# A change to a kernel

A Trainium2 kernel in Tile. Each change is traced through the code before it is run; then its result is given, and at the end why.

## The inputs

From the reference program:

~~~python
kernel_name = 'mk_flamingo_gated_d4_seqx_r4_4b5ea9'
~~~

The reference program's inputs, by name, type and shape:

~~~text
x: float32 [4, 512, 256]
ctx_1024: float32 [4, 64, 256]
mask_BxS_ff1: float32 [4, 512]
mask_BxS2_ik0: int32 [4, 64]
g_xattn: float32 [4]
g_ffn: float32 [4]
L0_xattn_Wf: float32 [256, 256]
L0_xattn_Wh: float32 [256, 256]
L0_xattn_b_att: float32 [256]
L0_xattn_v: float32 [256]
L0_xattn_W_ih0: float32 [1024, 512]
L0_xattn_W_hh0: float32 [1024, 256]
L0_xattn_b_ih0: float32 [1024]
L0_xattn_b_hh0: float32 [1024]
L0_xattn_W_ih1: float32 [1024, 256]
L0_xattn_W_hh1: float32 [1024, 256]
L0_xattn_b_ih1: float32 [1024]
L0_xattn_b_hh1: float32 [1024]
L0_ffn_w1: float32 [8, 256, 1024]
L0_ffn_b1: float32 [8, 1024]
L0_ffn_w2: float32 [8, 1024, 256]
L0_ffn_b2: float32 [8, 256]
L0_ffn_wr: float32 [256, 8]
L0_ffn_br: float32 [8]
L1_xattn_Wq_c: float32 [256, 256]
L1_xattn_bq_c: float32 [256]
L1_xattn_Wk_s: float32 [256, 256]
L1_xattn_bk_s: float32 [256]
L1_xattn_Wv_s: float32 [256, 256]
L1_xattn_bv_s: float32 [256]
L1_xattn_Wq_s: float32 [256, 256]
L1_xattn_bq_s: float32 [256]
L1_xattn_Wk_c: float32 [256, 256]
L1_xattn_bk_c: float32 [256]
L1_xattn_Wv_c: float32 [256, 256]
L1_xattn_bv_c: float32 [256]
L1_xattn_Wg: float32 [256, 512]
L1_xattn_bg: float32 [256]
L1_ffn_router_w: float32 [256, 8]
L1_ffn_w1: float32 [8, 256, 512]
L1_ffn_w3: float32 [8, 256, 512]
L1_ffn_w2: float32 [8, 512, 256]
L2_xattn_Ws: float32 [256, 256]
L2_xattn_W: float32 [256, 256]
L2_xattn_w: float32 [256, 1]
L2_xattn_b: float32 [1, 256]
L2_xattn_Wcw: float32 [1, 256]
L2_xattn_bcw: float32 [1]
L2_xattn_Wcb: float32 [1, 256]
L2_xattn_bcb: float32 [1]
L2_ffn_Wr: float32 [256, 8]
L2_ffn_br: float32 [8]
L2_ffn_W1: float32 [8, 256, 1024]
L2_ffn_b1: float32 [8, 1024]
L2_ffn_W2: float32 [8, 1024, 256]
L2_ffn_b2: float32 [8, 256]
L3_xattn_Wq: float32 [1024, 256]
L3_xattn_Wk: float32 [1024, 256]
L3_xattn_Wv: float32 [1024, 256]
L3_xattn_Wo: float32 [256, 1024]
L3_xattn_bo: float32 [256]
L3_ffn_rhs: float32 [256, 256]
~~~

## The kernel

This version passes the check below. Parts that the changes do not touch are left out, as marked.

~~~python
from collections import deque
from contextlib import ExitStack
import numpy as np
import concourse.bass as bass
import concourse.tile as tile
from concourse import bass_isa, mybir
from concourse._compat import with_exitstack
from concourse.bass import ds, ts
from concourse.masks import make_identity
FP = mybir.dt.float32
BF = mybir.dt.bfloat16
I32 = mybir.dt.int32
AF = mybir.ActivationFunctionType
ALU = mybir.AluOpType
AX = mybir.AxisListType
PSUM = bass.MemoryType.PSUM
P = 128
NB, S, D = 4, 512, 256
SC = 64
# ... lines 20 to 24 left out
KD = D // P
NE = 8
# ... lines 27 to 29 left out
class Net:
    def __init__(self, ctx, tc, a):
        self.tc, self.nc, self.a = tc, tc.nc, a
        nc = self.nc
        keep = ctx.enter_context(tc.tile_pool(name="keep", bufs=1))
# ... lines 35 to 39 left out
        self.ident = keep.tile([P, P], FP, name="ident")
        make_identity(nc, self.ident)
# ... lines 42 to 47 left out
        nc.scalar.activation(self.gate, graw, AF.Tanh)
        self.before = keep.tile([P, NE, NE], FP, name="before")
# ... lines 50 to 54 left out
        self.weights = ctx.enter_context(tc.tile_pool(name="weights", bufs=3))
        self.ready = {part: deque() for part in ("up", "down")}
        self.coming = {part: deque() for part in ("up", "down")}
        self.expect(0, NBLK)
    def expect(self, layer, times):
        for part in self.coming.values():
            part.extend((layer, e) for _ in range(times) for e in range(NE))
    def context(self):
        nc = self.nc
        self.ctxT = self.keep.tile([P, KD, NB * SC], FP, name="ctxT")
        with self.tc.tile_pool(name="ctxp", bufs=1) as pool, self.tc.tile_pool(
            name="ctxps", bufs=2, space=PSUM
        ) as psp:
            c = pool.tile([P, 2, D], FP, name="c")
            nc.sync.dma_start(c, self.a["ctx"].rearrange("(h p) d -> p h d", p=P))
            for k in range(KD):
                ps = psp.tile([P, 2, P], FP, name="ps")
                for h in range(2):
                    nc.tensor.transpose(ps[:, h, :], c[:, h, ts(k, P)], self.ident)
                nc.vector.tensor_copy(self.ctxT[:, k, :], ps.rearrange("p h s -> p (h s)"))
    def fetch(self, part=None):
        nc, a = self.nc, self.a
        for part in (part,) if part else ("up", "down"):
            if not self.coming[part]:
                continue
            layer, e = self.coming[part].popleft()
            if part == "down":
                w = self.weights.tile([P, F_MOE[layer] // P, D], FP, name=f"down_{layer}_{e}", tag="down")
                nc.sync.dma_start(w, a[f"L{layer}_w2"][e])
            else:
                w = self.weights.tile([P, 2048], FP, name=f"up_{layer}_{e}", tag="up")
                w = w.rearrange("p (k f) -> p k f", k=KD)
                nc.sync.dma_start(w, a[f"L{layer}_w1"][e])
            self.ready[part].append((layer, e, w))
    def take(self, part, layer, e):
        got = self.ready[part].popleft()
        assert got[:2] == (layer, e)
        return got[2]
def mm(nc, out, pairs):
    pairs = list(pairs)
    for i, (l, r) in enumerate(pairs):
        nc.tensor.matmul(out, lhsT=l, rhs=r, start=i == 0, stop=i == len(pairs) - 1)
# ... lines 97 to 101 left out
class Later:
    ENGINES = ("PE", "ACT", "DVE", "POOL", "SP")
    KINDS = ("soon", "chain", "bulk", "down")
    LAG = {"PE": 0, "ACT": 1, "DVE": 1, "POOL": 2, "SP": 4}
    BUFFERS = {"up": 2, "down": 2, "xn": 2, "g2": 1, "h": 2, "block": 2}
    def __init__(self, net):
        self.net = net
# ... lines 109 to 113 left out
    def add(self, engine, fn, after=(), cost=1.0, kind="bulk", takes=(), frees=()):
# ... lines 115 to 166 left out
def lstm(net):
    tc, nc, a = net.tc, net.nc, net.a
    with ExitStack() as st:
# ... lines 170 to 185 left out
        with tc.tile_pool(name="l_set", bufs=1) as pool, tc.tile_pool(
            name="l_setps", bufs=2, space=PSUM
        ) as psp:
# ... lines 189 to 208 left out
            net.fetch()
            net.fetch()
# ... lines 211 to 232 left out
            for gc in range(8):
                nc.vector.tensor_scalar_mul(diag[:, gc, :], net.ident, bsum[:, gc : gc + 1])
# ... lines 235 to 239 left out
            for c in range(2):
                ps = psp.tile([P, 512], FP, name="ps")
                mm(nc, ps[:, :256], ((wf[:, k, c, :], net.ctxT[:, k, :]) for k in range(KD)))
# ... lines 243 to 246 left out
            for pr in range(2):
                for q in range(4):
                    ps = psp.tile([P, 256], FP, name="ps")
                    mm(nc, ps, [
                        (net.ctxT[:, k, ts(pr, P)], wia[:, k, ts(q, 256)]) for k in range(KD)
                    ] + [(ones, diag[:, :, ts(q, 32)])])
                    nc.scalar.copy(fw[:, pr, ts(q, 256)], ps)
# ... lines 254 to 259 left out
        ctx = dict(
            one=st.enter_context(tc.tile_pool(name="l_one", bufs=1)),
            two=st.enter_context(tc.tile_pool(name="l_two", bufs=2)),
            step=st.enter_context(tc.tile_pool(name="l_step", bufs=2)),
            ps=st.enter_context(tc.tile_pool(name="l_ps", bufs=1, space=PSUM)),
            up=st.enter_context(tc.tile_pool(name="l_up", bufs=2, space=PSUM)),
            down=st.enter_context(tc.tile_pool(name="l_down", bufs=2, space=PSUM)),
        )
        recurrence(net, w, ctx)
def recurrence(net, w, pools):
    nc = net.nc
    one, two, psp = pools["one"], pools["two"], pools["ps"]
    later = Later(net)
    moe0 = load_moe0(net, one)
    ps = {
        "a": psp.tile([P, 64], FP, name="psa"),
        "f": psp.tile([P, 256], FP, name="psf"),
        "r": [psp.tile([P, SC], FP, name=f"psr{p}") for p in range(2)],
    }
# ... lines 279 to 289 left out
    for t in range(S):
# ... lines 291 to 294 left out
        if v == 0:
            n = t // TB
            assert n < 3 or all(x["at"] for x in used[n - 3])
            hb = two.tile([P, 2, TB, NB], FP, name="hb", bufs=3)
            cb = two.tile([P, 2, TB, NB], FP, name="cb", bufs=3)
# ... lines 300 to 306 left out
def norm_x(net, later, w, pools, xb, i):
    nc = net.nc
    dst = xb[i] = pools["two"].tile([P, KD, NB, P], FP, name="xb")
    w.setdefault("_xb", {})
    for b in range(NB):
        j = b * TPB + i
        box = {}
        def normal(j=j, box=box):
            box["xn"] = pools["two"].tile([P, D], FP, name="xn")
            yield nc.gpsimd.tensor_scalar(
                box["xn"], net.xtok[:, j, :], w["mv"][:, j, 0:1], w["rstd"][:, j : j + 1],
                ALU.subtract, ALU.mult,
            )
        def turn(box=box):
            box["ps"] = pools["up"].tile([P, KD, P], FP, name="ps_xt", tag="up")
            for k in range(KD):
                yield nc.tensor.transpose(box["ps"][:, k, :], box["xn"][:, ts(k, P)], net.ident)
        def out(b=b, box=box):
            yield nc.scalar.copy(dst[:, :, b, :], box["ps"])
        n = later.add("POOL", normal, kind="soon", takes=["xn"])
        t = later.add("PE", turn, [n], kind="soon", takes=["up"], frees=[("xn", n)])
        w["_xb"][i] = later.add("ACT", out, [t], kind="soon", frees=[("up", t)])
def gates_of_block(net, later, w, pools, xb, ge, n):
    nc = net.nc
    i, off = n // 4, 32 * (n % 4)
    for half in range(2):
# ... lines 333 to 338 left out
                        box["ps"] = pools["up"].tile([P, 2, 256], FP, name="ps_ge", tag="up")
# ... lines 340 to 349 left out
        def out(half=half, box=box):
            if half == 0:
                ge[n] = pools["two"].tile([P, 1024], FP, name="ge")
            yield nc.scalar.copy(
# ... lines 354 to 356 left out
def gates_of_x(net, out, ge, t):
    sel = net.ident.rearrange("p (b t) -> p b t", b=NB)[:, :, t % 32]
# ... lines 359 to 375 left out
def block_tasks(net, later, w, m, pools, n, hb, cb):
    nc, a = net.nc, net.a
    one, two, up, down = pools["one"], pools["two"], pools["up"], pools["down"]
    box = {}
    add = later.add
    def chain(*a, **k):
        return later.add(*a, kind="chain", **k)
    def load():
        box["xh"] = two.tile([P, 2, D], FP, name="xh")
# ... lines 385 to 390 left out
    for gp in range(4):
# ... lines 392 to 397 left out
                        cell["ps"] = up.tile([P, 2, 256], FP, name="ps_c", tag="up")
# ... lines 399 to 404 left out
        def act(gp=gp, cell=cell):
            if gp == 0:
                box["g"] = one.tile([P, 8, 256], FP, name="g2")
            for gc in (2 * gp, 2 * gp + 1):
                yield nc.scalar.activation(
                    box["g"][:, gc, :], cell["ps"][:, gc % 2, :], AF.Tanh,
                    bias=w["b1"][:, gc : gc + 1], scale=0.5 if gp == 2 else 0.25,
# ... lines 412 to 414 left out
    def cell_state():
        g, gp = box["g"], nc.gpsimd
        yield gp.tensor_scalar(g[:, 0:2], g[:, 0:2], 1.0, 2.0, ALU.add, ALU.mult)
# ... lines 418 to 422 left out
    def act():
        g = box["g"]
        yield nc.scalar.activation(g[:, 4:6], g[:, 0:2], AF.Tanh, scale=0.25)
# ... lines 426 to 437 left out
    for p in range(2):
        cell = {}
        def turn(p=p, cell=cell):
            cell["ps"] = up.tile([P, 2, P], FP, name="ps_ht", tag="up")
            for c in range(2):
                yield nc.tensor.transpose(
                    cell["ps"][:, c, :], box["g"][:, c, ts(p, P)], net.ident
                )
        def put(c, p=p, cell=cell):
            xq = box["xh"][:, p, :].rearrange("p (q c r) -> p c q r", q=4, c=2)[:, c]
            yield nc.vector.scalar_tensor_tensor(
                xq, cell["ps"][:, c, :].rearrange("p (q r) -> p q r", q=4), w["gate"][:, 0:1], xq,
                ALU.mult, ALU.add,
            )
        def total(p=p):
            if p == 0:
                box["st"] = two.tile([P, 2, 6], FP, name="st")
                box["mv"] = two.tile([P, 2, 2], FP, name="mv2")
            yield nc.vector.bn_stats(box["st"][:, p, :], box["xh"][:, p, :])
            yield nc.vector.bn_aggr(box["mv"][:, p, :], box["st"][:, p, :])
        t = chain("PE", turn, hs, takes=["up"], frees=[("g2", acts[0])] if p else [])
# ... lines 459 to 461 left out
    def root():
        box["rs"] = two.tile([P, 2], FP, name="rs")
# ... lines 464 to 468 left out
    for p in range(2):
        cell = {}
        def normal(p=p, cell=cell):
            cell["xn"] = two.tile([P, D], FP, name="xn")
            yield nc.gpsimd.tensor_scalar(
                cell["xn"], box["xh"][:, p, :], box["mv"][:, p, 0:1], box["rs"][:, p : p + 1],
                ALU.subtract, ALU.mult,
            )
        def turn(cell=cell):
            cell["ps"] = up.tile([P, KD, P], FP, name="ps_xt", tag="up")
            for k in range(KD):
                yield nc.tensor.transpose(cell["ps"][:, k, :], cell["xn"][:, ts(k, P)], net.ident)
        def out(p=p, cell=cell):
            if p == 0:
                box["x"] = two.tile([P, KD, 256], FP, name="xm")
            yield nc.scalar.copy(box["x"][:, :, ts(p, P)], cell["ps"])
        k = chain("POOL", normal, [r], takes=["xn"])
        t = chain("PE", turn, [k], takes=["up"], frees=[("xn", k)])
# ... lines 487 to 496 left out
    def tile(name, *shape):
        box[name] = two.tile([P, *shape], FP, name=f"r_{name}")
        return box[name]
    v, N2 = nc.vector, (2, NE)
    steps = [
        lambda: v.tensor_add(tile("lg", *N2), box["pr"], bc(m["br"], 1, 2)),
        lambda: v.tensor_reduce(tile("mx", 2), box["lg"], AX.X, ALU.max),
# ... lines 504 to 509 left out
        lambda: v.tensor_reduce(tile("rank", *N2), box["over"], AX.X, ALU.add),
        lambda: v.scalar_tensor_tensor(tile("two", *N2), box["rank"], 1.5, box["e"], ALU.is_lt, ALU.mult),
        lambda: v.tensor_reduce(tile("den", 2), box["two"], AX.X, ALU.add),
        lambda: v.reciprocal(box["den"], box["den"]),
        lambda: v.scalar_tensor_tensor(box["two"], box["rank"], 0.5, box["e"], ALU.is_lt, ALU.mult),
        lambda: v.tensor_mul(tile("comb", *N2), box["two"], bc(box["den"], 2, NE)),
# ... lines 516 to 522 left out
    def turn():
        box["pc"] = up.tile([NE, 2, P], FP, name="ps_ct", tag="up")
        for p in range(2):
            yield nc.tensor.transpose(box["pc"][:, p, :], box["comb"][:, p, :], net.ident)
    def out():
        box["cT"] = two.tile([NE, 256], FP, name="cT")
        yield nc.scalar.copy(box["cT"], box["pc"].rearrange("p b t -> p (b t)"))
    comb = last
    t = chain("PE", turn, [comb], takes=["up"])
    t = chain("ACT", out, [t], 0.6, frees=[("up", t)])
    for p in range(2):
        cell = {}
        def prod(p=p, cell=cell):
            cell["ps"] = down.tile([P, D], FP, name="ps_b2", tag="down")
# ... lines 537 to 541 left out
            yield nc.vector.tensor_add(xj, xj, cell["ps"])
        q = chain("PE", prod, [t], takes=["down"])
        chain("DVE", put, [q], frees=[("down", q)])
    def first(e, ex):
        gs = []
        for fp in range(4):
            cell = {}
            def part(f, k, cell=cell):
                if "w" not in ex:
                    ex["w"] = net.take("up", 0, e)
                if not cell:
                    cell["ps"] = up.tile([P, 2, 256], FP, name="ps_up", tag="up")
# ... lines 554 to 557 left out
            def act(fp=fp, cell=cell):
                if fp == 0:
                    ex["h"] = two.tile([P, 8, 256], FP, name="h", tag="h")
# ... lines 561 to 571 left out
    def second(e, ex):
        gs = []
        for p in range(2):
            cell = {}
            def part(f, p=p, cell=cell):
                if "down" not in ex:
                    ex["down"] = net.take("down", 0, e)
                if not cell:
                    cell["ps"] = down.tile([P, D], FP, name="ps_down", tag="down")
                yield nc.tensor.matmul(
                    cell["ps"], lhsT=ex["h"][:, f, ts(p, P)], rhs=ex["down"][:, f, :],
                    start=f == 0, stop=f == 7,
                )
            def put(p=p, cell=cell):
                xj = box["xh"][:, p, :]
                yield nc.vector.scalar_tensor_tensor(
                    xj, cell["ps"], box["comb"][:, p, e : e + 1], xj, ALU.mult, ALU.add
# ... lines 589 to 591 left out
    exs = [{} for _ in range(NE)]
    fetched = w.setdefault("_fetched", {})
    last_put, gelus, takers = None, {}, {}
    for ph in range(NE + 1):
# ... lines 596 to 604 left out
        for i, (parts, put) in enumerate(second(ph - 1, exs[ph - 1]) if ph else []):
            tasks = [
                add(
                    "PE", f, [gelus[ph - 1], fetched.get(("down", n, ph - 1))], kind="down",
                    takes=[] if j else ["down"],
# ... lines 610 to 614 left out
            last_put = add("DVE", put, [last_d, comb], frees=[("down", tasks[0])])
        for part, e, task in (
            ("up", ph, last_u if ph < NE else None), ("down", ph - 1, last_d if ph else None)
        ):
            if task:
                fetched[(part, n + (e + 2) // NE, (e + 2) % NE)] = add(
                    "SP", lambda part=part: net.fetch(part) or (), [task]
# ... lines 622 to 630 left out
def lstm_step(net, sp, ps, w, later, ge, t, h, hnew, cnew, ga, ganext):
# ... lines 632 to 641 left out
    hw = sp.tile([P, 2, 32], FP, name="hw")
# ... lines 643 to 650 left out
    e = sp.tile([P, 2, 2, 2, SC], FP, name="e")
    for p in range(2):
        pin(nc.vector.tensor_add(e[:, p], w["fproj"][:, p], bc(hw[:, :, ts(p, 2)], 3, SC)))
    pin(nc.scalar.activation(e[:, 0], e[:, 0], AF.Tanh))
    for c in range(2):
        pin(nc.scalar.activation(e[:, 1, c], e[:, 1, c], AF.Tanh))
# ... lines 657 to 666 left out
    stat = sp.tile([P, 2, 3], FP, name="stat")
    al = sp.tile([P, 2, SC], FP, name="al")
    alT = sp.tile([P, 2, 32], FP, name="alT")
    alb = sp.tile([P, 2, NB], FP, name="alb")
    for p in range(2):
        pin(nc.vector.tensor_reduce(stat[:, p, 0:1], ps["r"][p], AX.X, ALU.max, negate=True))
# ... lines 673 to 677 left out
    for p in range(2):
        pin(nc.vector.transpose(alT[:, p], al[:, p, 0:32]))
        pin(nc.vector.reciprocal(stat[:, p, 2:3], stat[:, p, 1:2]))
        pin(nc.vector.scalar_tensor_tensor(
            alb[:, p], alT[:, p, 0:NB], stat[:, p, 2:3], w["own"][:, p], ALU.mult, ALU.mult
# ... lines 683 to 690 left out
    gt = sp.tile([P, 8, 32], FP, name="gt")
# ... lines 692 to 694 left out
    pin(nc.scalar.activation(
        ga[:, 0:4].rearrange("p g c b -> p (g c) b"), gt[:, :, 0:NB], AF.Tanh, scale=0.5
    ))
    u = sp.tile([P, 2, 2, NB], FP, name="u")
    pin(nc.vector.scalar_tensor_tensor(
        u.rearrange("p g c b -> p g (c b)"), ga[:, 0:2].rearrange("p g c b -> p g (c b)"), 1.0,
        ga.rearrange("p (s x) c b -> p s x (c b)", x=2)[:, 1:3, 0], ALU.add, ALU.mult,
    ))
    pin(nc.vector.scalar_tensor_tensor(ganext[:, 4], u[:, 1], 0.5, u[:, 0], ALU.mult, ALU.add))
    tcn = sp.tile([P, 2, NB], FP, name="tcn")
    pin(nc.scalar.activation(tcn, ganext[:, 4], AF.Tanh, scale=0.5))
# ... lines 706 to 708 left out
    pin(nc.vector.scalar_tensor_tensor(hnew, ga[:, 3], 1.0, tcn, ALU.add, ALU.mult))
# ... lines 710 to 712 left out
def weave(main, side, ratio):
    due = 0.0
    for _ in main:
# ... lines 716 to 719 left out
    for _ in side:
        pass
def run(pieces):
    for _ in pieces:
        pass
def chain(*gens):
    for g in gens:
        yield from g
# ... lines 728 to 738 left out
class Tail:
    def __init__(self, net, ctx):
        tc = net.tc
        self.net, self.nc = net, Ordered(tc)
        self.norm_pool = ctx.enter_context(tc.tile_pool(name="t_norm", bufs=2))
        self.moe_pool = ctx.enter_context(tc.tile_pool(name="t_moe", bufs=2))
        self.up = ctx.enter_context(tc.tile_pool(name="t_up", bufs=3, space=PSUM))
        self.down = ctx.enter_context(tc.tile_pool(name="t_down", bufs=2, space=PSUM))
        self.side = ctx.enter_context(tc.tile_pool(name="t_side", bufs=2, space=PSUM))
        self.acc = ctx.enter_context(tc.tile_pool(name="t_acc", bufs=1, space=PSUM))
    def ps(self, *shape):
        return self.side.tile(list(shape), FP, name="ps_side", tag="side")
def norm(t, b, out, turned=True):
    net, pool = t.net, t.norm_pool
# ... lines 753 to 763 left out
    for i in range(TPB):
        nc.vector.tensor_scalar(
            xn[:, i, :], net.xtok[:, b * TPB + i, :], mv[:, i, 0:1], rstd[:, i : i + 1],
            ALU.subtract, ALU.mult,
        )
    yield
    if turned:
        xT = out["xT"] = pool.tile([P, KD, S], FP, name="xT", bufs=3)
        for k in range(KD):
            ps = t.ps(P, TPB, P)
            for i in range(TPB):
                nc.tensor.transpose(ps[:, i, :], xn[:, i, ts(k, P)], net.ident)
            src = ps.rearrange("p i t -> p (i t)")
            if k:
                nc.scalar.copy(xT[:, k, :], src)
# ... lines 779 to 791 left out
def ranked(t, layer, m, xT, rank, key):
    net, pool = t.net, t.moe_pool
    nc = t.nc
    ps = t.ps(P, TPB, NE)
    for i in range(TPB):
        mm(nc, ps[:, i, :], ((xT[:, k, ts(i, P)], m["wr"][:, k, :]) for k in range(KD)))
    lg = pool.tile([P, TPB, NE], FP, name="lg")
    if layer == 1:
        nc.vector.tensor_copy(lg, ps)
    else:
        nc.vector.tensor_add(lg, ps, bc(m["br"], 1, TPB))
    yield
    mx = pool.tile([P, TPB], FP, name="mx")
    nc.vector.tensor_reduce(mx, lg, AX.X, ALU.max)
    nc.vector.tensor_sub(key, lg, bc(mx, 2, NE))
    nc.scalar.activation(key, key, AF.Exp)
    yield
    if layer == 2:
        den = pool.tile([P, TPB], FP, name="den")
        nc.vector.tensor_reduce(den, key, AX.X, ALU.add)
        nc.vector.reciprocal(den, den)
        nc.vector.tensor_mul(key, key, bc(den, 2, NE))
    by = lg if layer == 1 else key
    over = pool.tile([P, TPB, NE, NE], FP, name="over", bufs=1)
    same = pool.tile([P, TPB, NE, NE], FP, name="same", bufs=1)
    nc.vector.tensor_tensor(over, bc(by, 2, NE), bc(by, 3, NE), ALU.is_gt)
    nc.vector.tensor_tensor(same, bc(by, 2, NE), bc(by, 3, NE), ALU.is_equal)
    nc.vector.tensor_mul(same, same, bc(net.before, 1, TPB))
    nc.vector.tensor_add(over, over, same)
    nc.vector.tensor_reduce(rank, over, AX.X, ALU.add)
    yield over
def ready_moe(t, m, b, out):
    net, pool = t.net, t.moe_pool
    nc = t.nc
    yield from norm(t, b, out)
    pr = pool.tile([P, TPB, NE], FP, name="pr")
    rank = pool.tile([P, TPB, NE], FP, name="rank")
    over = None
    for over in ranked(t, 2, m, out["xT"], rank, pr):
        yield
    comb = out["comb"] = pool.tile([P, TPB, NE], FP, name="comb")
    nc.vector.tensor_mul(over, over, bc(pr, 2, NE))
    nc.vector.tensor_reduce(comb, over, AX.X, ALU.add)
    nc.vector.tensor_add(comb, comb, pr)
    nc.vector.tensor_single_scalar(comb, comb, 0.8, ALU.is_lt)
    nc.vector.tensor_single_scalar(rank, rank, 0.5, ALU.is_lt)
    nc.vector.tensor_max(comb, comb, rank)
    nc.vector.tensor_mul(comb, comb, pr)
    nc.vector.tensor_scalar_mul(comb, comb, net.gate[:, 1, 2:3])
    yield
    ps = t.ps(NE, TPB, P)
    for i in range(TPB):
        nc.tensor.transpose(ps[:, i, :], comb[:, i, :], net.ident)
    combT = pool.tile([NE, S], FP, name="combT", bufs=1)
    nc.scalar.copy(combT, ps.rearrange("p i t -> p (i t)"))
    yield
    for h in range(2):
        ps = t.ps(P, 2, D)
        for i in range(2):
            mm(nc, ps[:, i, :], [(combT[:, ts(2 * h + i, P)], m["b2"])])
        xj = net.xtok[:, b * TPB + 2 * h : b * TPB + 2 * h + 2, :]
        nc.vector.tensor_add(xj, xj, ps)
        yield
def moe(t, m, b, got):
    net = t.net
    nc = t.nc
    nfc = F_MOE[2] // P
    for e in range(NE):
        up, down = net.take("up", 2, e), net.take("down", 2, e)
        h = t.hidden.tile([P, nfc, S], FP, name="h2")
        for f in range(nfc):
            ps = t.up.tile([P, S], FP, name="ps_up", tag="up")
            mm(nc, ps, ((up[:, k, ts(f, P)], got["xT"][:, k, :]) for k in range(KD)))
            nc.scalar.activation(h[:, f, :], ps, AF.Relu, bias=m["b1"][:, e, f : f + 1])
            yield
        net.fetch("up")
        for i in range(TPB):
            j = b * TPB + i
            ps = t.down.tile([P, D], FP, name="ps_down", tag="down")
            mm(nc, ps, ((h[:, f, ts(i, P)], down[:, f, :]) for f in range(nfc)))
            nc.vector.scalar_tensor_tensor(
                net.xtok[:, j, :], ps, got["comb"][:, i, e : e + 1], net.xtok[:, j, :],
                ALU.mult, ALU.add,
            )
            yield
        net.fetch("down")
# ... lines 878 to 883 stand in the diff
        self.m, self.pool = m, pool
        self.dram = pool["dram"]
        one = pool["one"]
        ones = one.tile([P, P], FP, name="ones")
        nc.vector.memset(ones, 1.0)
        self.ones, self.upper = ones, one.tile([P, P], FP, name="upper")
        nc.gpsimd.memset(self.upper, 1.0)
        nc.gpsimd.affine_select(
            out=self.upper, in_=self.upper, compare_op=ALU.is_gt, fill=0.0, base=0,
            pattern=[[1, P]], channel_multiplier=-1,
        )
        ps = t.ps(P, P)
        mm(nc, ps, [(ones, self.upper)])
        self.col = one.tile([P, P], FP, name="col")
        nc.vector.tensor_copy(self.col, ps)
        ps = t.ps(P, GJ)
        mm(nc, ps, [(self.upper, ones[:, 0:GJ])])
        self.tok = one.tile([P, GJ], FP, name="tok")
        nc.vector.scalar_tensor_tensor(self.tok, self.col[:, 0:GJ], 128.0, ps, ALU.mult, ALU.add)
def picks(t, pk, g, batches, out):
    net, pool, nc = t.net, t.moe_pool, t.nc
    two = pk.pool["two"]
    rank = two.tile([P, GJ, NE], FP, name="g_rank")
    key = two.tile([P, GJ, NE], FP, name="g_key")
    rows = out["rows"] = pk.dram.tile([GB * S, D], FP, name="rows")
    for n, b in enumerate(batches):
        got = {}
        yield from batches[b]()
        yield from norm(t, b, got)
        nc.sync.dma_start(rows[ts(n, S), :].rearrange("(i p) d -> p i d", p=P), got["xn"])
        here = ts(n, TPB)
        for _ in ranked(t, 1, pk.m, got["xT"], rank[:, here, :], key[:, here, :]):
            yield
    v = nc.vector
    def tile(name, *shape, dt=FP):
        x = out[name] = two.tile([P, *shape], dt, name=f"g_{name}")
        return x
    sel = tile("sel", GJ, NE)
    v.tensor_single_scalar(sel, rank, 1.5, ALU.is_lt)
    ps = t.ps(P, 2, GJ, NE)
    mm(nc, ps[:, 0], [(pk.upper, sel)])
    mm(nc, ps[:, 1], [(pk.ones, sel)])
    tot, pos = tile("tot", GJ + 1, NE), tile("pos", GJ, NE)
    v.memset(tot[:, 0, :], 0.0)
    v.tensor_copy(tot[:, 1:, :], ps[:, 1])
    v.tensor_copy(pos, ps[:, 0])
    yield
    both, first = tile("both", GJ, NE), tile("first", GJ, NE)
    den, cw = tile("den", GJ), tile("cw", 2, GJ)
    v.tensor_mul(both, sel, key)
    v.tensor_reduce(den, both, AX.X, ALU.add)
    v.reciprocal(den, den)
    v.tensor_scalar(den, den, net.gate[:, 1, 1:2], 0.5, ALU.mult, ALU.mult)
    v.tensor_mul(both, both, bc(den, 2, NE))
    v.scalar_tensor_tensor(first, rank, 0.5, both, ALU.is_lt, ALU.mult)
    v.tensor_sub(both, both, first)
    v.tensor_reduce(cw[:, 0, :], first, AX.X, ALU.add)
    v.tensor_reduce(cw[:, 1, :], both, AX.X, ALU.add)
    yield
    for j in range(1, GJ + 1):
        v.tensor_add(tot[:, j, :], tot[:, j, :], tot[:, j - 1, :])
    nb, start, upto = tile("nb", NE), tile("start", NE), tile("upto", NE, NE)
    v.tensor_scalar(nb, tot[:, GJ, :], 1.0 / 128, 63.5 / 128, ALU.mult, ALU.add)
# ... lines 947 to 952 stand in the diff
    v.tensor_copy(tile("expert", NP1, dt=I32), eb)
    yield
    v.tensor_add(pos, pos, tot[:, 0:GJ, :])
    v.tensor_scalar_mul(start, start, 128.0)
    v.tensor_add(pos, pos, bc(start, 1, GJ))
    v.tensor_mul(pos, pos, sel)
    v.scalar_tensor_tensor(first, rank, 0.5, pos, ALU.is_lt, ALU.mult)
    v.tensor_sub(pos, pos, first)
    place = tile("place", 2, GJ)
    v.tensor_reduce(place[:, 0, :], first, AX.X, ALU.add)
    v.tensor_reduce(place[:, 1, :], pos, AX.X, ALU.add)
    v.tensor_copy(tile("index", 2, GJ, dt=I32), place)
    blk = tile("blk", 2, GJ)
    v.tensor_scalar(blk, place, 1.0 / 128, -63.5 / 128, ALU.mult, ALU.add)
    v.tensor_scalar(blk, blk, ROUND, ROUND, ALU.add, ALU.subtract)
    v.scalar_tensor_tensor(place, blk, -128.0, place, ALU.mult, ALU.add)
    yield
    ps = t.ps(P, NP1)
    for k in range(2):
        for j in range(GJ):
            hot = two.tile([P, P], FP, name="hot")
            v.tensor_scalar(hot, pk.col, place[:, k, j : j + 1], None, ALU.is_equal)
            val = two.tile([P, NP1], FP, name="val")
            v.tensor_scalar(
                val, pk.col[:, 0:NP1], blk[:, k, j : j + 1], pk.tok[:, j : j + 1],
                ALU.is_equal, ALU.mult,
            )
            nc.tensor.matmul(
                ps, lhsT=hot, rhs=val, start=k == j == 0, stop=k == 1 and j == GJ - 1
            )
            if j % 4 == 3:
                yield
    v.tensor_copy(tile("token", NP1, dt=I32), ps)
    yield
def picked(t, pk, got):
    net, nc = t.net, t.nc
    sp, two = net.nc.sync, pk.pool["two"]
    three = pk.pool["three"]
    res = got["res"] = pk.dram.tile([NP1 * P, D], FP, name="res")
    w, x, h = {}, {}, {}
    def fetch(i):
        if i >= NP1:
            return
        up = net.weights.tile([P, 2, KD, 512], FP, name="up_1", tag="up")
        down = net.weights.tile([P, 4, D], FP, name="down_1", tag="down")
        e = sp.value_load(got["expert"][0:1, i : i + 1], min_val=0, max_val=NE - 1)
        for dst, n in ((up[:, 0], "w1"), (up[:, 1], "w3"), (down, "w2")):
            sp.dma_start(dst, net.a[f"L1_{n}"][ds(e, 1)].rearrange("e p k f -> p (e k) f"))
        w[i] = up, down
    def gather(i):
        if i >= NP1:
            return
        xg = three.tile([P, D], FP, name="xg", tag="rows")
        nc.gpsimd.indirect_dma_start(
            out=xg[:, :], out_offset=None, in_=got["rows"][:, :],
            in_offset=bass.IndirectOffsetOnAxis(ap=got["token"][:, i : i + 1], axis=0),
        )
        x[i] = xg
    def turn(i):
        ps = t.ps(P, KD, P)
        for k in range(KD):
# ... lines 1014 to 1055 stand in the diff
        for k in range(2):
            y = pk.pool["three"].tile([P, D], FP, name="yg", tag="rows")
            nc.gpsimd.indirect_dma_start(
                out=y[:, :], out_offset=None, in_=got["res"][:, :],
                in_offset=bass.IndirectOffsetOnAxis(ap=got["index"][:, k, j : j + 1], axis=0),
            )
            xj = net.xtok[:, g * GJ + j, :]
            nc.vector.scalar_tensor_tensor(
                xj, y, got["cw"][:, k, j : j + 1], xj, ALU.mult, ALU.add
            )
        yield
def load_l1(net, pool):
    nc, a = net.nc, net.a
    w = {}
    for n in ("wqc", "wks", "wvs", "wqs", "wkc", "wvc"):
        w[n] = pool.tile([P, KD, D], FP, name=f"l1_{n}")
        nc.sync.dma_start(w[n], a[f"L1_{n}"])
    w["wg"] = pool.tile([P, 2 * KD, D], FP, name="l1_wg")
    nc.sync.dma_start(w["wg"], a["L1_wg"])
    w["b"] = pool.tile([P, 7, 2], FP, name="l1_b")
    nc.sync.dma_start(w["b"], a["L1_b"])
    w["interp"] = pool.tile([SC, S], FP, name="l1_interp")
    nc.sync.dma_start(w["interp"], a["interp"])
    return w
BIAS = {n: i for i, n in enumerate(("qc", "ks", "vs", "qs", "kc", "vc", "g"))}
def context_l1(t, w, pool):
    net = t.net
    nc = t.nc
    w["hbg"] = pool.tile([P, 2], FP, name="hbg")
    nc.vector.tensor_scalar_mul(w["hbg"], w["b"][:, 6, :], 0.5)
    for n in ("ks", "qs"):
        w[f"{n}T"] = pool.tile([P, 2, NB * SC], FP, name=f"{n}T")
        for oc in range(2):
            ps = t.ps(P, NB * SC)
            mm(nc, ps, ((w[f"w{n}"][:, k, ts(oc, P)], net.ctxT[:, k, :]) for k in range(KD)))
            nc.vector.tensor_scalar_add(w[f"{n}T"][:, oc, :], ps, w["b"][:, BIAS[n], oc : oc + 1])
    w["vs"] = pool.tile([SC, NB, D], FP, name="vs")
    for b in range(NB):
        ps = t.ps(SC, D)
        mm(nc, ps, ((net.ctxT[:, k, ts(b, SC)], w["wvs"][:, k, :]) for k in range(KD)))
        nc.vector.tensor_copy(w["vs"][:, b, :], ps)
def both_ways(t, w, pool, b):
    net = t.net
    nc = t.nc
    def b_of(n, oc):
        return w["b"][:, BIAS[n], oc : oc + 1]
    got = {}
    yield from norm(t, b, got)
    xs = [got["xT"][:, k, :] for k in range(KD)]
    qcT = pool.tile([P, 2, S], FP, name="qcT", tag="qo")
    kcT = pool.tile([P, 2, S], FP, name="kcT")
    for dst, n in ((qcT, "qc"), (kcT, "kc")):
        for oc in range(2):
            ps = t.ps(P, S)
            mm(nc, ps, ((w[f"w{n}"][:, k, ts(oc, P)], xs[k]) for k in range(KD)))
            nc.scalar.activation(dst[:, oc, :], ps, AF.Identity, bias=b_of(n, oc))
            yield
    vc = pool.tile([P, TPB, D], FP, name="vc")
    for h in range(2):
        ps = t.ps(P, 2, D)
        for i in range(2):
            mm(nc, ps[:, i, :], (
                (xs[k][:, ts(2 * h + i, P)], w["wvc"][:, k, :]) for k in range(KD)
            ))
        nc.vector.tensor_copy(vc[:, ts(h, 2), :], ps)
        yield
    ps = t.ps(P, TPB, SC)
    for i in range(TPB):
        mm(nc, ps[:, i, :], (
            (qcT[:, oc, ts(i, P)], w["ksT"][:, oc, ts(b, SC)]) for oc in range(2)
        ))
    m1 = pool.tile([P, TPB], FP, name="m1")
    nc.vector.tensor_reduce(m1, ps, AX.X, ALU.max)
    a1 = pool.tile([P, TPB, SC], FP, name="a1")
    nc.vector.tensor_sub(a1, ps, bc(m1, 2, SC))
    nc.scalar.activation(a1, a1, AF.Exp, scale=1.0 / 16)
    yield
    ps = t.ps(SC, S)
    mm(nc, ps, ((w["qsT"][:, oc, ts(b, SC)], kcT[:, oc, :]) for oc in range(2)))
    m2 = pool.tile([SC, 3], FP, name="m2")
    nc.vector.tensor_reduce(m2[:, 0:1], ps, AX.X, ALU.max)
    nc.vector.tensor_scalar_mul(m2[:, 0:1], m2[:, 0:1], -1.0 / 16)
    a2 = pool.tile([SC, S], FP, name="a2")
    nc.scalar.activation(a2, ps, AF.Exp, bias=m2[:, 0:1], scale=1.0 / 16, accum_out=m2[:, 1:2])
    yield
    nc.vector.tensor_reduce(m1, a1, AX.X, ALU.add)
# ... lines 1142 to 1147 left out
    for i in range(TPB):
        nc.tensor.transpose(pt[:, i, :], a1[:, i, :], net.ident)
    a1T = pool.tile([SC, S], FP, name="a1T")
    nc.scalar.copy(a1T, pt.rearrange("p i t -> p (i t)"))
    yield
    pt = t.ps(P, TPB, SC)
    for i in range(TPB):
        nc.tensor.transpose(pt[:, i, :], a2[:, ts(i, P)], net.ident[:SC, :SC])
# ... lines 1156 to 1158 left out
    ps = t.ps(SC, D)
    mm(nc, ps, ((a2T[:, i, :], vc[:, i, :]) for i in range(TPB)))
# ... lines 1161 to 1164 left out
    for oc in range(2):
        ps = t.ps(P, S)
        mm(nc, ps, [(w["vs"][:, b, ts(oc, P)], a1T)])
        nc.scalar.activation(mix[:, oc, :], ps, AF.Identity, bias=b_of("vs", oc))
        ps = t.ps(P, S)
        mm(nc, ps, [(s2c[:, ts(oc, P)], w["interp"])])
# ... lines 1171 to 1173 left out
    for oc in range(2):
        ps = t.ps(P, S)
        mm(nc, ps, ((w["wg"][:, kk, ts(oc, P)], mix[:, kk, :]) for kk in range(4)))
        nc.scalar.activation(out[:, oc, :], ps, AF.Tanh, bias=w["hbg"][:, oc : oc + 1], scale=0.5)
        yield
    for oc in range(2):
        nc.vector.tensor_sub(mix[:, oc, :], mix[:, oc, :], mix[:, 2 + oc, :])
        nc.vector.scalar_tensor_tensor(
            out[:, oc, :], out[:, oc, :], 1.0, mix[:, oc, :], ALU.add, ALU.mult
        )
        nc.vector.scalar_tensor_tensor(
            out[:, oc, :], out[:, oc, :], 0.5, mix[:, 2 + oc, :], ALU.mult, ALU.add
        )
        yield
    for h in range(2):
        ps = t.ps(P, 2, 2, P)
        for i in range(2):
            for oc in range(2):
                nc.tensor.transpose(ps[:, i, oc, :], out[:, oc, ts(2 * h + i, P)], net.ident)
        xj = net.xtok[:, b * TPB + 2 * h : b * TPB + 2 * h + 2, :].rearrange("p i d -> p (i d)")
        nc.vector.scalar_tensor_tensor(
            xj, ps.rearrange("p i o t -> p (i o t)"), net.gate[:, 0, 1:2], xj, ALU.mult, ALU.add
        )
        yield
def load_l2(net, pool):
# ... lines 1199 to 1208 left out
    w["mask"] = pool.tile([P, NB * SC], I32, name="l2_mask")
    nc.sync.dma_start(w["mask"], a["mask"].partition_broadcast(P))
    return w
def context_l2(t, w, pool):
    net = t.net
# ... lines 1214 to 1218 left out
    for ec in range(KD):
        ps = t.ps(P, NB * SC)
        mm(nc, ps, ((w["ws"][:, k, ts(ec, P)], net.ctxT[:, k, :]) for k in range(KD)))
# ... lines 1222 to 1225 left out
    for m in range(2):
        nc.vector.tensor_copy(rep[:, m], bc(w["vec"][:, 2 + m, :], 2, P))
        ps = t.ps(P, NB * SC)
        mm(nc, ps, ((rep[:, m, k, :], net.ctxT[:, k, :]) for k in range(KD)))
# ... lines 1230 to 1234 left out
    nc.vector.tensor_scalar(offv, offv, -1.0, 1.0, ALU.mult, ALU.add)
    nc.vector.tensor_scalar_mul(offv, offv, -1e30)
    yield
def additive(t, w, pool, b):
    net = t.net
    nc = t.nc
    got = {}
    yield from norm(t, b, got)
    featT = pool.tile([P, KD, S], FP, name="featT", tag="fy")
    for ec in range(KD):
        ps = t.ps(P, S)
        mm(nc, ps, ((w["w"][:, k, ts(ec, P)], got["xT"][:, k, :]) for k in range(KD)))
# ... lines 1247 to 1250 left out
    before = None
    for i, ec in [*groups, (None, None)]:
        hs = []
        for q in range(4) if i is not None else ():
            col = b * SC + 16 * q + i
            h = pool.tile([P, S], FP, name="h", bufs=8)
            nc.scalar.activation(
                h, featT[:, ec, :], AF.Tanh, bias=w["txtT"][:, ec, col : col + 1]
# ... lines 1259 to 1269 left out
        before = (i, ec, hs)
# ... lines 1271 to 1274 left out
    ps = t.ps(P, TPB, P)
    for i in range(TPB):
        nc.tensor.transpose(ps[:, i, :], rt[:, ts(i, P)], net.ident)
# ... lines 1278 to 1286 left out
    nc.vector.tensor_reduce(mx, rho, AX.X, ALU.max)
# ... lines 1288 to 1290 left out
    nc.vector.tensor_reduce(mx, rho, AX.X, ALU.add)
# ... lines 1292 to 1294 left out
    for m in range(2):
        nc.vector.tensor_mul(prod, rho, bc(w["cw"][:, m, ts(b, SC)], 1, TPB))
        nc.vector.tensor_reduce(wb[:, m, :], prod, AX.X, ALU.add)
        nc.vector.tensor_mul(wb[:, m, :], wb[:, m, :], mx)
        nc.scalar.activation(wb[:, m, :], wb[:, m, :], AF.Tanh, bias=w["bc"][:, m : m + 1])
# ... lines 1300 to 1303 left out
    for i in range(TPB):
        nc.scalar.activation(
            y[:, i, :], got["xn"][:, i, :], AF.Identity, bias=wb[:, 1, i : i + 1],
            scale=wb[:, 0, i : i + 1],
# ... lines 1308 to 1329 left out
def context_l3(t, w, pool):
    net = t.net
# ... lines 1332 to 1336 left out
    for pr in range(NP):
        ps = t.ps(P, NB * SC)
        mm(nc, ps, ((w["wk"][:, k, ts(pr, P)], net.ctxT[:, k, :]) for k in range(KD)))
        nc.vector.tensor_copy(w["kT"][:, pr, :], ps)
        yield
    for b in range(NB):
        ps = t.ps(P, 512)
        for par in range(2):
            mm(nc, ps[ts(par, 64), :], (
                (net.ctxT[:, k, ts(b, SC)], w["wv"][:, k, ts(par, 512)]) for k in range(KD)
            ))
        nc.scalar.copy(w["v"][:, b].rearrange("p n d -> p (n d)"), ps)
        yield
    w["identb"] = pool.tile([P, P], BF, name="identb")
    nc.vector.tensor_copy(w["identb"], net.ident)
    ab = pool.tile([P, KD, D], FP, name="ab", tag="at", bufs=2)
    rsc = w["rsc"] = pool.tile([P, D], FP, name="rsc")
    for k in range(KD):
        nc.vector.scalar_tensor_tensor(
            ab[:, k, :], w["rhs"][:, k, :], -1.0, w["rhs"][:, k, :], ALU.mult, ALU.max
# ... lines 1357 to 1360 left out
    nc.vector.tensor_scalar(rsc, rsc, 1e-12, 1.0 / 127.0, ALU.max, ALU.mult)
# ... lines 1362 to 1369 left out
def heads(t, w, pool, b):
    net = t.net
    nc = t.nc
    got = {}
    yield from norm(t, b, got)
    qT = pool.tile([P, NP, S], FP, name="qT", tag="qo")
    for pr in range(NP):
        ps = t.ps(P, S)
        mm(nc, ps, ((w["wq"][:, k, ts(pr, P)], got["xT"][:, k, :]) for k in range(KD)))
        nc.scalar.copy(qT[:, pr, :], ps)
        yield
    atT = pool.tile([P, NP, S], FP, name="atT", tag="atT")
    for i in range(TPB):
# ... lines 1383 to 1385 left out
        for par in range(2):
            ps = t.ps(P, NP, SC)
            r = ts(par, 64)
            for pr in range(NP):
                mm(nc, ps[:, pr, :], [(qT[r, pr, ts(i, P)], w["kT"][r, pr, ts(b, SC)])])
            nc.vector.tensor_reduce(m[:, par, :], ps, AX.X, ALU.max)
            nc.vector.tensor_sub(ev[:, par], ps, bc(m[:, par, :], 2, SC))
            yield
        nc.scalar.activation(at, at, AF.Exp, scale=0.125)
        sm = pool.tile([P, NP, 2], FP, name="sm", bufs=2)
        nc.vector.tensor_reduce(sm, at, AX.X, ALU.add)
# ... lines 1397 to 1399 left out
        for half in range(2):
            pt = t.ps(P, 4, P)
            for n in range(4):
                nc.tensor.transpose(
                    pt[:, n, :], at[:, half * 4 + n].rearrange("p o s -> p (o s)"), net.ident
                )
            nc.scalar.copy(atT[:, ts(half, 4), ts(i, P)], pt)
            yield
    oT = pool.tile([P, NP, S], FP, name="oT", tag="qo")
    for pr in range(NP):
        ps = t.ps(P, S)
        for par in range(2):
            r = ts(par, 64)
            mm(nc, ps[r, :], [(w["v"][r, b, pr, :], atT[r, pr, :])])
        if pr % 2:
            nc.scalar.copy(oT[:, pr, :], ps)
# ... lines 1416 to 1418 left out
    for i in range(TPB):
        ps = t.ps(P, D)
        mm(nc, ps, [(oT[:, pr, ts(i, P)], w["wo"][:, pr, :]) for pr in range(NP)] + [
# ... lines 1422 to 1424 left out
        nc.vector.scalar_tensor_tensor(xj, ps, net.gate[:, 0, 3:4], xj, ALU.mult, ALU.add)
        yield
def quantised(t, w, pool, b, out):
    net = t.net
    nc = t.nc
    got = {}
    yield from norm(t, b, got, turned=False)
    xn = got["xn"]
    lsc = pool.tile([P, TPB], FP, name="lsc")
    linv = pool.tile([P, TPB], FP, name="linv")
    nc.vector.tensor_reduce(lsc, xn, AX.X, ALU.max, apply_absolute_value=True)
    nc.vector.tensor_scalar(lsc, lsc, 1e-12, 1.0 / 127.0, ALU.max, ALU.mult)
# ... lines 1437 to 1439 left out
    for i in range(TPB):
        j = b * TPB + i
        y = pool.tile([P, D], FP, name="yq", bufs=2)
        nc.vector.tensor_scalar(y, xn[:, i, :], linv[:, i : i + 1], ROUND, ALU.mult, ALU.add)
# ... lines 1444 to 1450 left out
        nc.scalar.copy(qT, pt)
        ps = t.ps(P, D)
        mm(nc, ps, ((qT[:, k, :], w["qr"][:, k, :]) for k in range(KD)))
        nc.vector.scalar_tensor_tensor(y, ps, lsc[:, i : i + 1], w["rsc"], ALU.mult, ALU.mult)
        nc.vector.scalar_tensor_tensor(
            y, y, net.gate[:, 1, 3:4], net.xtok[:, j, :], ALU.mult, ALU.add
# ... lines 1457 to 1460 left out
def gated_blocks_kernel(ctx: ExitStack, tc: tile.TileContext, a, out):
    net = Net(ctx, tc, a)
# ... lines 1463 to 1466 left out
    got = [{} for _ in range(NB)]
    pairs = [{} for _ in range(2)]
    def second(b):
        return ready_moe(t, m2, b, got[b])
    with tc.tile_pool(name="attn2", bufs=1, side="right") as p2, ExitStack() as st:
        pool = {
            n: st.enter_context(tc.tile_pool(name=f"picks_{n}", bufs=k, side="right"))
            for n, k in (("one", 1), ("two", 2), ("three", 4))
        }
        pool["dram"] = st.enter_context(
            tc.tile_pool(name="picks_dram", bufs=2, space=bass.MemoryType.DRAM)
        )
        with tc.tile_pool(name="attn1", bufs=1) as p1:
# ... lines 1480 to 1488 left out
            run(layer1(0))
# ... lines 1490 to 1496 left out
        for _ in range(3):
            net.fetch()
        weave(moe(t, m2, 0, got[0]), chain(back(t, pk, 1, pairs[1]), additive(t, w2, p2, 2), second(1)), 1.0)
        weave(moe(t, m2, 1, got[1]), chain(additive(t, w2, p2, 3), second(2)), 1.0)
# ... lines 1501 to 1504 left out
    weave(
        moe(t, m2, 2, got[2]),
        chain(second(3), context_l3(t, w3, p3), layer3(0), layer3(1)), 1.35,
    )
    weave(moe(t, m2, 3, got[3]), layer3(2), 0.6)
    run(layer3(3))
# ... lines 1511 to 1520 left out
def _interpolation():
    pos = (np.arange(S, dtype=np.float32) + np.float32(0.5)) * np.float32(SC / S) - np.float32(0.5)
    pos = np.clip(pos, 0.0, SC - 1).astype(np.float32)
    lo = np.floor(pos).astype(np.int32)
    hi = np.minimum(lo + 1, SC - 1)
    w = pos - lo.astype(np.float32)
    m = np.zeros((SC, S), np.float32)
    np.add.at(m, (lo, np.arange(S)), np.float32(1) - w)
    np.add.at(m, (hi, np.arange(S)), w)
    return m
def _layout(i):
# ... lines 1532 to 1569 left out
    for n in names:
        a["L1_w" + n.replace("_", "")] = _rows(i[f"L1_xattn_W{n}"].T)
# ... lines 1572 to 1583 left out
def kernel(**inputs):
    import concourse.bacc as _bacc
    import concourse.tile as _tile
    from concourse.bass_utils import run_bass_kernel_spmd as _run
# ... lines 1588 to 1599 left out
~~~

## The check

Each version is built for the chip and then run in the instruction-level simulator with its race detector on. The run must end, and the outputs must be finite and agree with the reference within bounds. A version can fail by a data race, a semaphore race, a deadlock, NaN or inf, wrong values, a read of memory that it has not written, or a refusal by the build. The simulator fills memory that was never written with NaN and refuses most reads of bytes that still belong to an earlier tile. Tile gives a tile its slot at its first write; tiles of one tag take their slots in the order in which the code first writes them, while other ready work may be reordered; a deadlock over slots is found when the kernel is built.

## Change 1, to the kernel above

~~~diff
--- before.py
+++ after.py
@@ -878,6 +878,7 @@
 GB = 2
 GJ = GB * TPB
 NP1 = 2 * GJ + NE - 1
+NS1 = 20
 class Picks:
     def __init__(self, t, m, pool):
         net, nc = t.net, t.nc
@@ -947,6 +948,7 @@
     v.tensor_scalar(nb, nb, ROUND, ROUND, ALU.add, ALU.subtract)
     v.tensor_mul(upto, net.before, bc(nb, 1, NE))
     v.tensor_reduce(start, upto, AX.X, ALU.add)
+    v.tensor_reduce(tile("blocks", 1, dt=I32), nb, AX.X, ALU.add)
     past, eb = tile("past", NP1, NE - 1), tile("eb", NP1)
     v.tensor_tensor(past, bc(start[:, 1:], 1, NP1), bc(pk.col[:, 0:NP1], 2, NE - 1), ALU.is_le)
     v.tensor_reduce(eb, past, AX.X, ALU.add)
@@ -1014,42 +1016,50 @@
             nc.tensor.transpose(ps[:, k, :], x[i][:, ts(k, P)], net.ident)
         xT = x[i] = two.tile([P, KD, P], FP, name="xT_1")
         nc.vector.tensor_copy(xT, ps)
-    for i in range(3):
-        fetch(i)
-        gather(i)
-    yield
-    turn(0)
-    yield
-    for i in range(NP1 + 2):
-        if i < NP1:
-            up = w[i][0]
-            ps = [t.up.tile([P, 512], FP, name="ps_up", tag="up") for _ in range(2)]
-            for n in range(2):
-                mm(nc, ps[n], ((x[i][:, k, :], up[:, n, k, :]) for k in range(KD)))
-            h[i] = two.tile([P, 512], FP, name="h_1")
-            nc.scalar.activation(h[i], ps[0], AF.Tanh, scale=0.5)
-            nc.vector.scalar_tensor_tensor(h[i], h[i], 1.0, ps[0], ALU.add, ALU.mult)
-            nc.vector.tensor_mul(h[i], h[i], ps[1])
-            yield
-        if i and i <= NP1:
-            ps = t.ps(P, 4, P)
-            for f in range(4):
-                nc.tensor.transpose(ps[:, f, :], h[i - 1][:, ts(f, P)], net.ident)
-            h[i - 1] = two.tile([P, 4, P], FP, name="hT_1")
-            nc.scalar.copy(h[i - 1], ps)
-            yield
-        if i > 1:
-            ps = t.down.tile([P, D], FP, name="ps_down", tag="down")
-            mm(nc, ps, ((h[i - 2][:, f, :], w[i - 2][1][:, f, :]) for f in range(4)))
-            y = two.tile([P, D], FP, name="y_1")
-            nc.vector.tensor_copy(y, ps)
-            nc.sync.dma_start(res[ts(i - 2, P), :], y)
-            yield
-        if i + 1 < NP1:
-            turn(i + 1)
-            yield
-        fetch(i + 3)
-        gather(i + 3)
+    def blocks(lo, hi):
+        def ask(i):
+            if i < hi:
+                fetch(i)
+                gather(i)
+        for i in range(lo, lo + 3):
+            ask(i)
+        yield
+        turn(lo)
+        yield
+        for i in range(lo, hi + 2):
+            if i < hi:
+                up = w[i][0]
+                ps = [t.up.tile([P, 512], FP, name="ps_up", tag="up") for _ in range(2)]
+                for n in range(2):
+                    mm(nc, ps[n], ((x[i][:, k, :], up[:, n, k, :]) for k in range(KD)))
+                h[i] = two.tile([P, 512], FP, name="h_1")
+                nc.scalar.activation(h[i], ps[0], AF.Tanh, scale=0.5)
+                nc.vector.scalar_tensor_tensor(h[i], h[i], 1.0, ps[0], ALU.add, ALU.mult)
+                nc.vector.tensor_mul(h[i], h[i], ps[1])
+                yield
+            if lo < i <= hi:
+                ps = t.ps(P, 4, P)
+                for f in range(4):
+                    nc.tensor.transpose(ps[:, f, :], h[i - 1][:, ts(f, P)], net.ident)
+                h[i - 1] = two.tile([P, 4, P], FP, name="hT_1")
+                nc.scalar.copy(h[i - 1], ps)
+                yield
+            if i > lo + 1:
+                ps = t.down.tile([P, D], FP, name="ps_down", tag="down")
+                mm(nc, ps, ((h[i - 2][:, f, :], w[i - 2][1][:, f, :]) for f in range(4)))
+                y = two.tile([P, D], FP, name="y_1")
+                nc.vector.tensor_copy(y, ps)
+                nc.sync.dma_start(res[ts(i - 2, P), :], y)
+                yield
+            if i + 1 < hi:
+                turn(i + 1)
+                yield
+            ask(i + 3)
+    yield from blocks(0, NS1)
+    n = nc.values_load(got["blocks"][0:1, 0:1], min_val=0, max_val=NP1)
+    with net.tc.If(n > NS1):
+        run(blocks(NS1, NP1))
+    yield
 def back(t, pk, g, got):
     net, nc = t.net, t.nc
     for j in range(GJ):
~~~

### Trace

1. The diff, hunk by hunk.
 - `NS1 = 20` is a new constant beside `NP1 = 2 * GJ + NE - 1`.
 - In `picks`, `v.tensor_reduce(tile("blocks", 1, dt=I32), nb, AX.X, ALU.add)` adds an SBUF tile `g_blocks`, `[128, 1]` int32, in the `two` pool. It is written by a VectorE sum of `nb`, `[128, 8]` fp32.
 - In `picked`, the loop becomes `blocks(lo, hi)`, with local `ask` guarded by `hi`. Tags: `up`/`down` weights (3 slots), `rows` (4), `xT_1`, `h_1`, `hT_1`, `y_1` (2 each), PSUM tags `up` (3), `down` (2), `side` (2), and DRAM `res`.
 - `blocks(0, NS1)` always runs. Then `nc.values_load` reads `got["blocks"][0:1, 0:1]`, and `net.tc.If(n > NS1)` encloses `run(blocks(NS1, NP1))`.

2. Constants. GB = 2, and `TPB` must be 4, since S = 512 and P = 128. So GJ = 8 and NP1 = 16 + 7 = 23. The always-run part covers blocks 0 to 19, the conditional part 20, 21 and 22. A group has 1024 tokens with two picks each, 2048 rows in all, so at least 16 blocks and at most 23. `max_val=NP1` holds.

3. Is `nb` final where the new line reads it? `v.tensor_scalar(nb, nb, ROUND, ROUND, ALU.add, ALU.subtract)` is the last write before it, and the next printed lines only read `nb`. For a count of 1 the value before rounding is 64.5/128, which gives 1. For 128 it is 191.5/128, which gives 1. For 0 it is 63.5/128, which gives 0. That is the ceiling wanted. The counts come from the all-ones matmul, so every partition holds the same totals and row 0 is enough. The name `blocks` is written here and read as `got["blocks"]`; the existing `expert` entry crosses from `picks` to `picked` in the same manner.

4. Is the write of `g_blocks` legal? Input and output are in SBUF, four bytes each, and the reduced axis is the free one. The Trainium skill's VectorE page says compute is FP32 internally and integers are exact below 2^24, so a sum of at most 23 is numerically exact. The operand dtype is another matter: this is an add-reduction whose output is int32, not fp32. Every other printed `tensor_reduce` with `ALU.add` writes an FP tile. Where an integer is wanted, the printed code reduces into fp32 and converts separately: `v.tensor_reduce(eb, past, AX.X, ALU.add)` then `v.tensor_copy(tile("expert", NP1, dt=I32), eb)`; `place` is reduced in fp32 and then copied to `index`. The check names low-precision accumulation as a ground for refusal. No scope that lifts such a check stands in the printed lines around the new line. Whether int32 counts as low precision for the builder is not printed, so this place remains open, with a definite candidate for a refusal.

5. First trips of `blocks(0, 20)`. `ask(0)`, `ask(1)`, `ask(2)` fill the three weight slots and three of the four `rows` slots; `turn(0)` turns x[0]. At i = 0, the up matmuls use w[0], h[0] is formed, `turn(1)` runs and `ask(3)` follows. At i = 1, the condition `lo < 1 <= 20` transposes h[0]. At i = 2, `i > lo + 1` holds, block 0 is multiplied down and res rows 0 to 127 are written. These are the old loop's indices.

6. Middle and end. At i = 10, h[10] is formed, h[9] is transposed, res 8 is written and `ask(13)` fetches. At i = 16, `ask(19)` is the last fetch; `ask(20)` at i = 17 is stopped by `i < hi`. At i = 20, only h[19] and res 18 are handled; at i = 21, res 19. No w, x or h is left half-used. Each weight and row tile asked for has its reader in the same call.

7. The conditional call, lo = 20, hi = 23. `ask(20..22)` takes three slots that blocks 17 to 19 used, after their readers in code order. At i = 20, `lo < i` is false, so no transpose of h[19] recurs. At i = 21, h[20] is transposed; at i = 22, res 20 is written; at i = 24, res 22. The trips close cleanly.

8. If the branch is not taken, do unwritten rows of `res` reach an output? Then n ≤ 20. `place` is an expert's start block times 128 plus a rank within that expert, below n × 128 ≤ 2560. `back` gathers only the rows named by `index`, all written by blocks 0 to 19. NaN in rows 2560 and above is never fetched.

9. Deadlock through the branch? The body is traced by `run` without a yield, so no woven generator's instruction is placed inside. `side` has two slots; each `t.ps` in the body is read before the next one is needed. `up` has three and the body needs two per trip, released by the activation and vector lines. A y tile waits for its own store. None of this forms a printed cycle.

10. `nc.values_load` is called on `t.nc`, an `Ordered`, whose definition lies in lines 728-738, left out. Whether it passes the call through, and how it orders instructions across the branch, cannot be read here. The register read of `g_blocks` follows its VectorE write, and the language's dependency tracking supplies that semaphore.

11. Weighing. Indices, slots, row coverage and rounding all close. What does not close is the int32 add-reduction, met when the line is traced, before any simulation and on every schedule; the unseen `Ordered` wrapper is second. The forecast is a build refusal at the `blocks` reduction, with real uncertainty because the rule's exact dtype condition is not printed.

Verdict before the run: the build refuses it (chance of passing: 40 in 100).

### Result

The version was refused by the build.

~~~text
ValueError: Not accumulating in float32! This might be a precision bug. Fix or silence `with nc.allow_low_precision(reason=...):`
  line 1607, in kernel: gated_blocks_kernel(tc, args, out)
  line 1499, in gated_blocks_kernel: run(layer1(0))
  line 723, in run: for _ in pieces:
  line 951, in picks: v.tensor_reduce(tile("blocks", 1, dt=I32), nb, AX.X, ALU.add)
~~~

## Trying a fix

Step 4 found this fault: the `ALU.add` reduction at line 951 writes `tile("blocks", 1, dt=I32)`, which the builder rejects as "Not accumulating in float32!". The repair must sum `nb` into an fp32 tile and convert that sum to int32 with a copy, as `eb` and `expert` do.

~~~diff
--- before.py
+++ after.py
@@ -949,5 +949,7 @@
     v.tensor_mul(upto, net.before, bc(nb, 1, NE))
     v.tensor_reduce(start, upto, AX.X, ALU.add)
-    v.tensor_reduce(tile("blocks", 1, dt=I32), nb, AX.X, ALU.add)
+    total = tile("total", 1)
+    v.tensor_reduce(total, nb, AX.X, ALU.add)
+    v.tensor_copy(tile("blocks", 1, dt=I32), total)
     past, eb = tile("past", NP1, NE - 1), tile("eb", NP1)
     v.tensor_tensor(past, bc(start[:, 1:], 1, NP1), bc(pk.col[:, 0:NP1], 2, NE - 1), ALU.is_le)
~~~

The reduction now accumulates in fp32, and the copy converts an exact integer of at most 23, so this refusal should go. The new tag `g_total` adds two small slots to the `two` pool, four bytes of data per partition each. The larger risk is what the refusal hid: `nc.values_load` and `net.tc.If` pass through the unprinted `Ordered` wrapper, and the branch opens inside a generator that is woven with others. Chance of passing: 60 in 100.

The patched version passed the check.

The run confirms that an fp32 sum copied to int32 builds and that `nc.values_load` and the `If` pass the check; it does not show whether the branch was taken, and the patched version was not run on a chip. The patch cures the fault for the check, adds one small tile and one copy, and gives up no part of the change. The forecast's branch "inside a generator that is woven with others" guesses at left-out lines. Its words that `net.tc.If` passes through `Ordered` are false: `Net` keeps the `TileContext` itself as `self.tc`, and only `nc.values_load` is called on the `Ordered` object.

## Why change 1 failed

The deciding rule comes from the message: the builder wants an add-reduction accumulated in float32, and raises while tracing the call in `picks`, before any schedule exists. Before the change the printed add-reductions kept to it, since each wrote an FP tile, and no `nc.allow_low_precision` stands in the printed lines around the call. The refusal concerns the declared output dtype and not a number that would have come out wrong.

On a chip. The build refuses this version, so no program exists and nothing reaches a chip.

The trace in hindsight. Step 4 decided it. That a builder's check covers int32 was an inference there; the message confirms it. One sentence of step 4 is false: the check as printed does not name low-precision accumulation, only a refusal by the build. The rest of the step does not need that sentence.

Step 10 rested on the left-out `Ordered`. The patched version keeps `nc.values_load` and the `If`, so the build and the simulator accept them there. The index, slot and deadlock findings of steps 5 to 9 were not run in the failing version; the pass of the patched version agrees with them. It adds no fill of the rows of `res` from block 20 on, so it is in keeping with step 8. The result does not show which way the branch went, so neither step 7's trips nor step 8's unwritten rows are known to have been exercised.

To carry over. When a change adds an add-reduction, check the dtype of its output tile: the builder asks for float32 and refuses int32 unless low precision is allowed, even for a small sum that fp32 holds exactly. Compare it with how the kernel makes its other integer tiles.
